# A change to a kernel

A Trainium2 kernel in raw Bass. Each change is traced through the code before it is run; then its result is given, and at the end why.

## The inputs

The reference program's inputs, by name, type and shape:

~~~text
x: float32 [128, 128, 128]
adj: float32 [128, 128, 128]
nodemask: float32 [128, 128]
L0_gnn_W1: float32 [5, 128, 256]
L0_gnn_b1: float32 [5, 256]
L0_gnn_W2: float32 [5, 256, 128]
L0_gnn_b2: float32 [5, 128]
L0_gnn_fusion_w: float32 [5]
L1_gnn_Wq: float32 [128, 128]
L1_gnn_Wk: float32 [128, 128]
L1_gnn_Wv: float32 [128, 128]
L1_gnn_Wo: float32 [128, 128]
L1_gnn_bo: float32 [128]
L2_gnn_W: float32 [128, 128]
L2_gnn_b: float32 [128]
L3_gnn_weight: float32 [5, 128, 128]
L3_gnn_w_ih: float32 [384, 128]
L3_gnn_w_hh: float32 [384, 128]
L3_gnn_b_ih: float32 [384]
L3_gnn_b_hh: float32 [384]
~~~

## The kernel

This version passes the check below. Parts that the changes do not touch are left out, as marked.

~~~python
from contextlib import ExitStack
import concourse.bass as bass
from concourse import mybir
F32 = mybir.dt.float32
ALU = mybir.AluOpType
ACT = mybir.ActivationFunctionType
AX_X = mybir.AxisListType.X
P = 128
GB = 4
NG = 2
W = GB * P
HEADS, DH = 8, 16
NN, NS = 25, 32
GROUPS = [list(range(25)), [0, 1, 2, 3, 4, 5, 6, 7, 8], [0, 9, 10, 11, 12, 13, 14],
          [6, 7, 8, 12, 13, 14], [3, 4, 5, 9, 10, 11]]
NK = len(GROUPS)
LAYERS = 5
LN_EPS, ADJ_EPS = 1e-5, 1e-6
SCALE = float(DH) ** -0.5
PER = dict(
    l0_prep=10 * NG, l0_pow=NG, y_mm=NG, y_t=NG, w1_mm=2 * NG, hid_t=2 * NG, z_mm=2 * NG, z_lo=NG, z_hi=NG,
    o_mm=NG, o_relu=NG, fused=2 * NG, fused_mm=NG, y1=NG,
    ln1=3 * NG, ln1_pow=NG, ln2=3 * NG, ln2_pow=NG, ln3=3 * NG, ln3_pow=NG, x1=NG, x2=NG,
    adjt_mm=NG, adj_t=NG, adj_te=NG, x1t_mm=NG, x1_t=NG, x1_b=NG, k_mm=NG, q_mm=NG, v_mm=NG, k_t=NG, q_t=NG, v_p=NG,
    s_mm=GB * NG, s_max=GB * NG, s_neg=GB * NG, e_act=2 * GB * NG, et_mm=2 * GB * NG, p_t=2 * GB * NG,
    av_mm=GB * NG, o_t=2 * NG, u_mm=2 * NG, den=2 * NG, o_n=2 * NG, ont_mm=2 * NG, on_t=2 * NG, wo_mm=2 * NG, y2=2 * NG,
    deg=3 * NG, deg_pow=NG, dinv=NG, x2t_mm=NG, x2_t=NG, t_mm=NG, t_b=NG, t_d=NG, a_mm=NG, a_relu=NG, y3=NG,
)
PER_GRU = dict(
    a_bin=1, x3=1, x3t_mm=1, h_first=1, h_mm=LAYERS - 1, h_tok=LAYERS - 1,
    agg_mm=LAYERS, agg_t=LAYERS, r_mm=LAYERS, hn_mm=LAYERS, in_mm=LAYERS, zg_mm=LAYERS,
    r_act=LAYERS, u_act=LAYERS, n_act=LAYERS, z_act=LAYERS, rv=LAYERS, rw=LAYERS, hd=LAYERS, he=LAYERS, h_new=LAYERS,
    f_mm=1, y4=1, ln4=3, ln4_pow=1, x4=1,
)
LAG = 3
def attention_steps(half):
    at = (1, half)
    out = [(*at, "x1", 0, 2), (*at, "x1_t", 0, 2), (*at, "qkv", 0, 7)]
    for b in range(GB):
        out += [(*at, "s", b, 4), (*at, "t", b, 3)]
        if b == 2:
            out += [(*at, "on", 0, 2), (*at, "wo", 0, 1)]
        out += [(*at, "a", b, 1)]
        if b == 1:
            out += [(*at, "u", 0, 1)]
    return out + [(*at, "u", 1, 2), (*at, "on", 1, 2), (*at, "wo", 1, 2)]
def first_third_steps(half):
    end, last, start = (1 - half, 1 - half), (2 - half, 1 - half), (0, half)
    return [(*end, "l0_z", 0, 2), (*end, "l0_z", 1, 2), (*end, "l0_out", 0, 2),
            (*last, "x2", 0, 1), (*last, "x2_t", 0, 2), (*last, "l2_t", 0, 4), (*last, "l2_agg", 0, 3),
            (*end, "adj_t", 0, 2), (*end, "l0_add", 0, 3),
            (*start, "l0_prep", 0, 4), (*start, "l0_y", 0, 2), (*start, "l0_hid", 0, 3), (*start, "l0_hid", 1, 3)]
def gated_steps(half):
    this, other, new = (2, half), (3 - half, 1 - half), (2 - half, 1 - half)
    slots = [(*this, 0), (*other, 3), (*this, 1), (*other, 4), (*this, 2)]
    out = []
    for n, (lag, g, layer) in enumerate(slots):
        def step(kind, t):
            return lag, g, kind, layer, t
        if n == 0:
            out += [step("agg", 2)]
        out += [step("r", 2), step("hn", 1)]
        if n + 1 < len(slots):
            nxt = slots[n + 1]
            out += [(*nxt[:2], "turn", nxt[2], 1), step("in", 1), (*nxt[:2], "agg", nxt[2], 1), step("z", 2)]
        else:
            out += [step("in", 1), (*other, "end", 0, 1), (*new, "bin", 0, 0), (*new, "x3", 0, 0), step("z", 2),
                    (*new, "begin", 0, 1), (*other, "out", 0, 0)]
    return out
def body_steps():
    out = []
    for half in range(NG):
        timed = []
        for n, (thread, steps) in enumerate((("A", attention_steps(half)), ("B", first_third_steps(half)), ("R", gated_steps(half)))):
            total, at = sum(s[-1] for s in steps), 0
            for s in steps:
                timed.append((at / total, n, len(timed), thread, s[:-1]))
                at += s[-1]
        out += [(thread, *s) for _, _, _, thread, s in sorted(timed)]
    return out
BODY = body_steps()
SLOTS = [(g, k) for thread, _, g, kind, k in BODY if kind == "agg"]
BEFORE = {slot: SLOTS[n - 1] for n, slot in enumerate(SLOTS)}
LAG_OF = {(g, k): lag for thread, lag, g, kind, k in BODY if kind == "agg"}
def gnn_stack_kernel(nc, x, adj, nodemask, W1, b1, W2, b2, fusion_w, Wq, Wk, Wv, Wo, bo, L2W, L2b,
                     Wl, w_ih, w_hh, b_ih, b_hh, out):
    NB = x.shape[0]
    ITERS = NB // (GB * NG)
    with ExitStack() as ctx:
        def sb(name, shape, dt=F32):
            return ctx.enter_context(nc.sbuf_tensor(name, shape, dt))
        def sem(name):
            return ctx.enter_context(nc.semaphore(name))
        S = {name: sem(name) for name in PER}
        SG = {name: [sem(f"{name}_g{g}") for g in range(NG)] for name in PER_GRU}
        consts_ready, w_in, w_prep, w_mm, w_evac = (sem(n) for n in ("consts_ready", "w_in", "w_prep", "w_mm", "w_evac"))
        wait_over = sem("wait_over")
        w_exp, w_pool = sem("w_exp"), sem("w_pool")
        x_in = [sem(f"x_in{g}") for g in range(NG)]
        small_in = [sem(f"small_in{g}") for g in range(NG)]
        adj_in = [sem(f"adj_in{g}") for g in range(NG)]
        adjr_in = [sem(f"adjr_in{g}") for g in range(NG)]
        km_in = [sem(f"km_in{g}") for g in range(NG)]
        out_done = [sem(f"out_done{g}") for g in range(NG)]
        def wait(eng, name, it, k):
            eng.wait_ge(S[name], it * PER[name] + k)
        def wait_g(eng, name, g, it, k):
            eng.wait_ge(SG[name][g], it * PER_GRU[name] + k)
        def passed(eng):
            eng.sem_inc(wait_over, 1)
        def program(eng, steps):
            def iteration(it, some):
                for thread, lag, g, kind, k in BODY:
                    if not some or 0 <= it - lag < ITERS:
                        steps(it - lag, g, kind, k)
            for it in range(LAG):
                iteration(it, True)
            with eng.Fori(LAG, ITERS) as it:
                iteration(it, False)
            for it in range(ITERS, ITERS + LAG):
                iteration(it, True)
        ident = sb("ident", [P, P])
        ident_small = sb("ident_small", [P, NS])
        member = sb("member", [P, NK, NS])
        member_p = sb("member_p", [P, NK])
        member_x = sb("member_x", [P, NK, NS])
        half_neg = sb("half_neg", [P, NK])
# ... lines 128 to 172 left out
        rs = [[sb(f"rs_{g}{j}", [P, GB]) for j in range(3)] for g in range(NG)]
        x1 = [sb("x1", [P, GB, P])] * NG
        x1b = [sb("x1b", [P, GB, P])] * NG
        x2 = [sb("x2", [P, GB, P])] * NG
        y2 = [sb(f"y2_{g}", [P, GB, P]) for g in range(NG)]
        y3 = [sb(f"y3_{g}", [P, GB, P]) for g in range(NG)]
        adjT = [sb(f"adjT_{g}", [P, GB, P]) for g in range(NG)]
# ... lines 180 to 202 left out
        x3 = [sb(f"x3_{g}", [P, GB, P]) for g in range(NG)]
# ... lines 204 to 206 left out
        agg = [sb(f"agg_{g}", [P, W]) for g in range(NG)]
# ... lines 208 to 218 left out
        def bank(name):
            return ctx.enter_context(nc.psum_tensor(name, [P, 512], F32))
        S0, S1, M0, M1, M2, RT, RA, RB = (bank(n) for n in ("S0", "S1", "M0", "M1", "M2", "RT", "RA", "RB"))
        def cols(t):
            return t[:, :, :].rearrange("p b d -> p (b d)")
        def per_graph(v):
            return v.unsqueeze(2).broadcast_to([P, GB, P])
# ... lines 226 to 228 left out
        WEIGHT_DMAS = 5 + 1 + 1 + 1 + 1 + 1 + 2 + 4 + 2 + 1
        block = ctx.enter_context(nc.Block())
        @block.sync
        def _(sp):
# ... lines 233 to 249 left out
            def load_small(g, it, again):
                b0 = it * (NG * GB) + g * GB
                for b in range(GB):
                    if again and b == 0:
                        wait(sp, "y_mm", it - 1, g + 1)
                    sp.dma_start(adjc[g][NS * b:NS * b + NS, :], adj[bass.ds(b0 + b, 1), 0:NS, 0:NS].rearrange("a n d -> (a n) d"))\
                        .then_inc(small_in[g], 16)
                    sp.dma_start(xs[g][NS * b:NS * b + NS, :], x[bass.ds(b0 + b, 1), 0:NS, :].rearrange("a n d -> (a n) d"))\
                        .then_inc(small_in[g], 16)
            def load(g, it, again):
                b0 = it * (NG * GB) + g * GB
                if g:
                    wait(sp, "adj_t", it, g)
                    wait(sp, "deg", it, 3 * g)
                elif again:
                    wait(sp, "adj_t", it - 1, NG)
                    wait(sp, "deg", it - 1, 3 * NG)
                sp.dma_start(adjn[g][:, :, :], ar[:, bass.ds(b0, GB), :]).then_inc(adj_in[g], 16)
                if again:
                    wait(sp, "x1", it - 1, g + 1)
                sp.dma_start(xin[g][:, :, :], xr[:, bass.ds(b0, GB), :]).then_inc(x_in[g], 16)
            def load_again(g, it, again):
                b0 = it * (NG * GB) + g * GB
                if again:
                    wait_g(sp, "a_bin", g, it - 1, 1)
                sp.dma_start(adjr[g][:, :, :], ar[:, bass.ds(b0, GB), :]).then_inc(adjr_in[g], 16)
            def spread_keys(g, it):
                wait(sp, "k_t", it, g + 1)
                for h in range(HEADS):
                    r = slice(DH * h, DH * h + DH)
                    sp.dma_start(km[g][r, :, h, :], kT[g][r, :, :]).then_inc(km_in[g], 16)
            def store(g, it):
                b0 = it * (NG * GB) + g * GB
                wait_g(sp, "x4", g, it, 1)
                sp.dma_start(outr[:, bass.ds(b0, GB), :], x4[g][:, :, :]).then_inc(out_done[g], 16)
            ORDER = [(0, 0, "small"), (1, 0, "keys"), (3, 0, "store"), (2, 1, "again"), (0, 0, "load"),
                     (0, 1, "small"), (1, 1, "keys"), (3, 1, "store"), (1, 0, "again"), (0, 1, "load")]
            def iteration(it, some):
                for lag, g, what in ORDER:
                    if some and not 0 <= it - lag < ITERS:
                        continue
                    n = it - lag
                    again = not (some and n == 0)
                    if what == "keys":
                        spread_keys(g, n)
# ... lines 295 to 298 left out
                    elif what == "again":
                        load_again(g, n, again)
                    else:
                        store(g, n)
            for g in range(NG):
# ... lines 304 to 313 left out
        def _(pool):
            n = [0]
            def after(ins):
                n[0] += 1
                ins.then_inc(w_pool, 1)
                pool.wait_ge(w_pool, n[0])
            after(pool.memset(stage[:, BIAS, :], 0.0))
            after(pool.memset(ident[:, :], 0.0))
            after(pool.affine_select(out=ident[:, :], in_=ident[:, :], compare_op=ALU.not_equal, fill=1.0,
                                     base=0, pattern=[[-1, P]], channel_multiplier=1))
            after(pool.memset(member[:, :, :], 0.0))
            for c, nodes in enumerate(GROUPS):
                a = 0
                while a < len(nodes):
                    b = a
                    while b + 1 < len(nodes) and nodes[b + 1] == nodes[b] + 1:
                        b += 1
                    pool.memset(member[:, c, nodes[a]:nodes[b] + 1], 1.0)
                    a = b + 1
            for t in (nat, hid_t, vp[0], km[0], km[1]):
                after(pool.memset(t[tuple([slice(None)] * len(t.shape))], 0.0))
            pool.memset(vp[0][:, :, :, DH:DH + 1], 1.0)
            pool.memset(half_neg[:, :], -0.5).then_inc(consts_ready, 1)
            def root(v, r):
                return pool.tensor_tensor(r[:, :], v[:, :], half_neg[:, 0:GB], ALU.pow)
            def steps(it, g, kind, k):
                if kind == "l0_prep":
                    wait(pool, "l0_prep", it, 10 * g + 5)
                    pool.tensor_tensor(pow0[:, :], deg0_s[:, :], half_neg[:, :], ALU.pow).then_inc(S["l0_pow"], 1)
                elif kind == "l0_add":
                    wait(pool, "ln1", it, 3 * g + 3)
                    root(ve[g][0], rs[g][0]).then_inc(S["ln1_pow"], 1)
                elif kind == "adj_t":
                    wait(pool, "deg", it, 3 * g + 3)
                    root(deg_s[g], deg_p[g]).then_inc(S["deg_pow"], 1)
                elif kind == "x1":
                    wait(pool, "adj_t", it, g + 1)
                    passed(pool)
                    pool.tensor_scalar(cols(adjTe[g]), cols(adjT[g]), 1.0, ADJ_EPS, ALU.mult, ALU.add).then_inc(S["adj_te"], 1)
                elif kind == "x1_t":
                    wait(pool, "x1", it, g + 1)
                    pool.tensor_tensor(x1b[g][:, :, :], x1[g][:, :, :], bo_row[:, :].unsqueeze(1).broadcast_to([P, GB, P]), ALU.add)\
                        .then_inc(S["x1_b"], 1)
                elif kind == "wo" and k == 1:
                    wait(pool, "ln2", it, 3 * g + 3)
                    root(ve[g][1], rs[g][1]).then_inc(S["ln2_pow"], 1)
                elif kind == "l2_t":
                    wait(pool, "t_b", it, g + 1)
                    wait(pool, "dinv", it, g + 1)
                    pool.tensor_tensor(t_d[:, :, :], t_b[:, :, :], per_graph(dinv[g][:, :]), ALU.mult).then_inc(S["t_d"], 1)
                elif kind == "l2_agg":
                    wait(pool, "ln3", it, 3 * g + 3)
                    root(ve[g][2], rs[g][2]).then_inc(S["ln3_pow"], 1)
                elif kind == "z":
                    wait_g(pool, "n_act", g, it, k + 1)
                    pool.tensor_tensor(hd[g][:, :], hT[g][:, :], nn[g][:, :], ALU.subtract).then_inc(SG["hd"][g], 1)
                elif kind == "end":
                    wait_g(pool, "ln4", g, it, 3)
                    root(ve4[g], rs4[g]).then_inc(SG["ln4_pow"][g], 1)
            program(pool, steps)
        @block.scalar
        def _(act):
# ... lines 376 to 378 left out
            def steps(it, g, kind, k):
                n = GB * g + k
                if kind == "l0_y":
                    wait(act, "y_mm", it, g + 1)
                    act.activation(y_t[:, :, :, :].rearrange("p k b n -> p (k b n)"), M2[:, 0:NK * GB * NN], ACT.Copy).then_inc(S["y_t"], 1)
                elif kind == "l0_hid":
                    wait(act, "w1_mm", it, 2 * g + k + 1)
                    for c in range(NK):
# ... lines 387 to 389 left out
                    ins.then_inc(S["hid_t"], 1)
                elif kind == "l0_z" and k == 1:
                    wait(act, "z_mm", it, 2 * g + 2)
                    act.activation(z_s[:, NK - 1, :], M2[:, 0:P], ACT.Copy).then_inc(S["z_hi"], 1)
                elif kind == "l0_out":
                    wait(act, "o_mm", it, g + 1)
                    for c in range(NK):
                        ins = act.activation(o_r[:, c, :, :].rearrange("p b n -> p (b n)"), M2[:, c * GB * NN:(c + 1) * GB * NN],
                                             ACT.Relu, bias=fusion_b2[:, c:c + 1], scale=fusion[:, c:c + 1])
                    ins.then_inc(S["o_relu"], 1)
                elif kind == "adj_t":
                    wait(act, "adjt_mm", it, g + 1)
                    act.activation(cols(adjT[g]), M2[:, :], ACT.Copy).then_inc(S["adj_t"], 1)
                elif kind == "x1_t":
                    wait(act, "x1t_mm", it, g + 1)
                    act.activation(cols(xT[g]), M0[:, :], ACT.Copy).then_inc(S["x1_t"], 1)
                elif kind == "qkv":
                    wait(act, "k_mm", it, g + 1)
                    act.activation(cols(kT[g]), S0[:, :], ACT.Copy).then_inc(S["k_t"], 1)
                elif kind == "s":
                    wait(act, "s_neg", it, n + 1)
                    for h in range(HEADS):
                        S_ = S0 if h < GB else S1
                        ins = act.activation(e_s[:, h, :], S_[:, (h % GB) * P:(h % GB + 1) * P], ACT.Exp,
                                             bias=s_ng[:, h:h + 1], scale=SCALE)
                        if h % GB == GB - 1:
                            ins.then_inc(S["e_act"], 1)
                elif kind == "a" and k % 2:
                    wait(act, "av_mm", it, n + 1)
                    act.activation(o_ts[:, :, :, :].rearrange("p a h q -> p (a h q)"), M0[:, :], ACT.Copy).then_inc(S["o_t"], 1)
                elif kind == "on":
                    wait(act, "ont_mm", it, 2 * g + k + 1)
                    act.activation(on_ts[:, :, :].rearrange("p a q -> p (a q)"), M0[:, 0:2 * P], ACT.Copy).then_inc(S["on_t"], 1)
                elif kind == "x2_t":
                    wait(act, "x2t_mm", it, g + 1)
                    act.activation(cols(x2T[g]), M2[:, :], ACT.Copy).then_inc(S["x2_t"], 1)
                elif kind == "begin":
                    wait_g(act, "x3t_mm", g, it, 1)
                    act.activation(hT[g][:, :], RT[:, :], ACT.Copy).then_inc(SG["h_first"][g], 1)
# ... lines 429 to 431 left out
                elif kind == "r":
                    wait_g(act, "r_mm", g, it, k + 1)
                    act.activation(tr[g][:, :], RA[:, :], ACT.Tanh, bias=b_rz[:, 0:1], scale=0.5).then_inc(SG["r_act"][g], 1)
                elif kind == "hn":
                    wait_g(act, "hn_mm", g, it, k + 1)
                    act.activation(un[g][:, :], RB[:, :], ACT.Identity, bias=b_hn[:, 0:1]).then_inc(SG["u_act"][g], 1)
                elif kind == "z":
# ... lines 439 to 441 left out
                    act.activation(tz[g][:, :], RB[:, :], ACT.Tanh, bias=b_rz[:, 1:2], scale=0.5).then_inc(SG["z_act"][g], 1)
            program(act, steps)
        @block.vector
        def _(dve):
            n = [0]
            def after(ins):
                n[0] += 1
                ins.then_inc(w_prep, 1)
                dve.wait_ge(w_prep, n[0])
# ... lines 451 to 476 left out
            ins.then_inc(w_evac, 1)
            def moments(at, y, st, m, v):
                for b in range(GB):
                    ins = dve.bn_stats(st[:, b, :], y[:, b, :])
                at(ins, 1)
                passed(dve)
                for b in range(GB):
                    ins = dve.bn_aggr(m[:, b, :], st[:, b, :])
                at(ins, 2)
                at(dve.tensor_scalar(v[:, :], m[:, :, 1], LN_EPS, None, ALU.add), 3)
            def front_norm(it, g, j, y):
                name = f"ln{j}"
                def at(ins, k):
                    ins.then_inc(S[name], 1)
                    if k < 3:
                        wait(dve, name, it, 3 * g + k)
                moments(at, y, stats[j - 1], mv[g][j - 1], ve[g][j - 1])
            def last_norm(it, g):
                def at(ins, k):
                    ins.then_inc(SG["ln4"][g], 1)
                    if k < 3:
                        wait_g(dve, "ln4", g, it, k)
                moments(at, y4[g], stats4[g], mv4[g], ve4[g])
            def normalise(o, y, m, r):
                for b in range(GB):
                    ins = dve.tensor_scalar(o[:, b, :], y[:, b, :], m[:, b, 0:1], r[:, b:b + 1], ALU.subtract, ALU.mult)
                return ins
            def steps(it, g, kind, k):
                n = GB * g + k
                if kind == "l0_prep":
                    done = [10 * g]
                    def then(ins):
                        done[0] += 1
                        ins.then_inc(S["l0_prep"], 1)
                        wait(dve, "l0_prep", it, done[0])
                    dve.wait_ge(small_in[g], (it + 1) * (16 * 2 * GB))
                    then(dve.tensor_tensor(a_i[:, :], adjc[g][:, :], ident_small[:, :], ALU.add))
                    then(dve.tensor_tensor(a_m[:, :, :], member[:, :, :], a_i[:, :].unsqueeze(1).broadcast_to([P, NK, NS]), ALU.mult))
                    then(dve.tensor_reduce(deg0[:, :], a_m[:, :, :], AX_X, ALU.add))
                    then(dve.tensor_scalar(deg0_z[:, :], deg0[:, :], 0.0, None, ALU.is_equal))
                    then(dve.tensor_tensor(deg0_s[:, :], deg0[:, :], deg0_z[:, :], ALU.add))
                    wait(dve, "l0_pow", it, g + 1)
                    then(dve.scalar_tensor_tensor(dinv0[:, :], deg0[:, :], 0.0, pow0[:, :], ALU.not_equal, ALU.mult))
                    then(dve.tensor_tensor(dinv0m[:, :], dinv0[:, :], member_p[:, :], ALU.mult))
                    then(dve.tensor_tensor(a_row[:, :, :], a_i[:, :].unsqueeze(1).broadcast_to([P, NK, NS]),
                                           dinv0m[:, :].unsqueeze(2).broadcast_to([P, NK, NS]), ALU.mult))
                    then(dve.transpose(a_col[:, :, :].rearrange("p k n -> p (k n)"), a_row[:, :, :].rearrange("p k n -> p (k n)")))
                    for q in range(GB):
                        r = slice(NS * q, NS * q + NS)
                        ins = dve.tensor_tensor(nat[r, :, q, :], a_col[r, :, 0:NN],
                                                dinv0m[r, :].unsqueeze(2).broadcast_to([NS, NK, NN]), ALU.mult)
                    then(ins)
                elif kind == "l0_z" and k == 0:
                    wait(dve, "z_mm", it, 2 * g + 1)
                    dve.tensor_copy(z_s[:, 0:GB, :].rearrange("p k d -> p (k d)"), M2[:, :]).then_inc(S["z_lo"], 1)
                elif kind == "l0_out":
                    wait(dve, "o_relu", it, g + 1)
                    dve.tensor_tensor(o_m[:, :, :, :], o_r[:, :, :, :],
                                      member[:, :, 0:NN].unsqueeze(2).broadcast_to([P, NK, GB, NN]), ALU.mult).then_inc(S["fused"], 1)
                    wait(dve, "fused", it, 2 * g + 1)
                    dve.tensor_reduce(f_t[:, :], o_m[:, :, :, :].rearrange("p k b n -> p (b n) k"), AX_X, ALU.add)\
                        .then_inc(S["fused"], 1)
                elif kind == "l0_add":
                    dve.wait_ge(x_in[g], (it + 1) * 16)
                    wait(dve, "fused_mm", it, g + 1)
                    dve.tensor_tensor(xin[g][0:NN, :, :].rearrange("p b d -> p (b d)"), M2[0:NN, :],
                                      xin[g][0:NN, :, :].rearrange("p b d -> p (b d)"), ALU.add).then_inc(S["y1"], 1)
                    wait(dve, "y1", it, g + 1)
                    front_norm(it, g, 1, xin[g])
                elif kind == "adj_t":
                    dve.wait_ge(adj_in[g], (it + 1) * 16)
                    dve.tensor_reduce(deg[g][:, :], adjn[g][:, :, :], AX_X, ALU.add).then_inc(S["deg"], 1)
                    wait(dve, "deg", it, 3 * g + 1)
                    dve.tensor_scalar(deg_z[g][:, :], deg[g][:, :], 0.0, None, ALU.is_equal).then_inc(S["deg"], 1)
                    wait(dve, "deg", it, 3 * g + 2)
                    dve.tensor_tensor(deg_s[g][:, :], deg[g][:, :], deg_z[g][:, :], ALU.add).then_inc(S["deg"], 1)
                elif kind == "x1":
                    wait(dve, "ln1_pow", it, g + 1)
                    normalise(x1[g], xin[g], mv[g][0], rs[g][0]).then_inc(S["x1"], 1)
                elif kind == "x2":
                    wait(dve, "ln2_pow", it, g + 1)
                    normalise(x2[g], y2[g], mv[g][1], rs[g][1]).then_inc(S["x2"], 1)
                    wait(dve, "deg_pow", it, g + 1)
                    dve.scalar_tensor_tensor(dinv[g][:, :], deg[g][:, :], 0.0, deg_p[g][:, :], ALU.not_equal, ALU.mult)\
                        .then_inc(S["dinv"], 1)
                elif kind == "qkv":
                    wait(dve, "q_mm", it, g + 1)
                    dve.tensor_copy(cols(qT[g]), S1[:, :]).then_inc(S["q_t"], 1)
                    wait(dve, "v_mm", it, g + 1)
                    dve.tensor_copy(vp[g][:, :, :, 0:DH], M1[:, :].rearrange("p (b h d) -> p b h d", b=GB, h=HEADS))\
                        .then_inc(S["v_p"], 1)
                elif kind == "s":
                    wait(dve, "s_mm", it, n + 1)
                    dve.tensor_reduce(s_mx[:, 0:GB], S0[:, :].rearrange("p (h k) -> p h k", h=GB), AX_X, ALU.max)
                    dve.tensor_reduce(s_mx[:, GB:HEADS], S1[:, :].rearrange("p (h k) -> p h k", h=GB), AX_X, ALU.max)\
                        .then_inc(S["s_max"], 1)
                    wait(dve, "s_max", it, n + 1)
                    dve.tensor_scalar(s_ng[:, :], s_mx[:, :], -SCALE, None, ALU.mult).then_inc(S["s_neg"], 1)
                elif kind == "t":
                    wait(dve, "adj_te", it, g + 1)
                    for j, S_ in enumerate((S0, S1)):
                        wait(dve, "et_mm", it, 2 * n + j + 1)
                        dve.tensor_tensor(p_s[:, GB * j:GB * j + GB, :], S_[:, :].rearrange("p (h q) -> p h q", h=GB),
                                          adjTe[g][:, k, :].unsqueeze(1).broadcast_to([P, GB, P]), ALU.mult).then_inc(S["p_t"], 1)
                elif kind == "u":
# ... lines 582 to 585 left out
                    dve.tensor_tensor(o_ns[:, :, :, :], o4[:, :, :, 0:DH],
                                      den[:, :, :].unsqueeze(3).broadcast_to([P, 2, HEADS, DH]), ALU.mult).then_inc(S["o_n"], 1)
                elif kind == "wo":
                    wait(dve, "x1_b", it, g + 1)
                    wait(dve, "wo_mm", it, 2 * g + k + 1)
                    dve.tensor_tensor(y2[g][:, 2 * k:2 * k + 2, :].rearrange("p a d -> p (a d)"), M1[:, 0:2 * P],
                                      x1b[g][:, 2 * k:2 * k + 2, :].rearrange("p a d -> p (a d)"), ALU.add).then_inc(S["y2"], 1)
                    if k == 1:
                        wait(dve, "y2", it, 2 * g + 2)
                        front_norm(it, g, 2, y2[g])
                elif kind == "l2_t":
                    wait(dve, "t_mm", it, g + 1)
                    dve.tensor_tensor(t_b[:, :, :], M2[:, :].rearrange("p (b d) -> p b d", b=GB),
                                      l2b_row[:, :].unsqueeze(1).broadcast_to([P, GB, P]), ALU.add).then_inc(S["t_b"], 1)
                elif kind == "l2_agg":
                    wait(dve, "a_mm", it, g + 1)
                    wait(dve, "x2", it, g + 1)
                    dve.scalar_tensor_tensor(a_r[:, :, :], M2[:, :].rearrange("p (b d) -> p b d", b=GB), 0.0,
                                             per_graph(dinv[g][:, :]), ALU.max, ALU.mult).then_inc(S["a_relu"], 1)
                    wait(dve, "a_relu", it, g + 1)
                    dve.tensor_tensor(cols(y3[g]), cols(a_r), cols(x2[g]), ALU.add).then_inc(S["y3"], 1)
                    wait(dve, "y3", it, g + 1)
                    front_norm(it, g, 3, y3[g])
                elif kind == "bin":
                    dve.wait_ge(adjr_in[g], (it + 1) * 16)
                    dve.tensor_scalar(cols(a_bin[g]), cols(adjr[g]), 0.0, None, ALU.not_equal).then_inc(SG["a_bin"][g], 1)
                elif kind == "x3":
                    wait(dve, "ln3_pow", it, g + 1)
                    normalise(x3[g], y3[g], mv[g][2], rs[g][2]).then_inc(SG["x3"][g], 1)
                elif kind == "agg":
                    wait_g(dve, "agg_mm", g, it, k + 1)
                    dve.tensor_copy(agg[g][:, :], RT[:, :]).then_inc(SG["agg_t"][g], 1)
                elif kind == "hn":
                    wait_g(dve, "r_act", g, it, k + 1)
                    wait_g(dve, "u_act", g, it, k + 1)
# ... lines 621 to 646 left out
        def _(pe):
            def turn(o, i, rows=P):
                return pe.transpose(o, i, ident[0:rows, 0:rows])
            pe.wait_ge(consts_ready, 1)
            pe.wait_ge(w_in, 16 * WEIGHT_DMAS)
            banks = [S0, S1, M0, M1, RT]
            for i in range(18):
                ins = turn(banks[i // 4][:, (i % 4) * P:(i % 4 + 1) * P], stage[:, i, :])
                if i % 4 == 3 or i == 17:
                    ins.then_inc(w_mm, 1)
# ... lines 657 to 660 left out
            pe.wait_ge(w_evac, 7)
            def gate(o, l, c, w, g, last):
                if c is not None:
                    ins = pe.matmul(o[:, :], comp[:, l, c * P:(c + 1) * P], agg[g][:, :], start=True, stop=w is None)
                if w is not None:
                    ins = pe.matmul(o[:, :], w, hT[g][:, :], start=c is None, stop=True)
                ins.then_inc(SG[last][g], 1)
            def slot_before(name, it, g, k):
                g2, k2 = BEFORE[g, k]
                back = LAG_OF[g2, k2] - LAG_OF[g, k] + (SLOTS.index((g, k)) == 0)
                if not (isinstance(it, int) and not 0 <= it - back < ITERS):
                    wait_g(pe, name, g2, it - back, k2 + 1)
            def steps(it, g, kind, k):
                n = GB * g + k
                if kind == "l0_y":
                    wait(pe, "l0_prep", it, 10 * g + 10)
                    pe.wait_ge(small_in[g], (it + 1) * (16 * 2 * GB))
                    if not (isinstance(it, int) and it + g == 0):
                        wait(pe, "y1", it + g - 1, 2 - g)
                    pe.matmul(M2[:, 0:NK * GB * NN], xs[g][:, :], nat[:, :, :, :].rearrange("p k b n -> p (k b n)"),
                              start=True, stop=True).then_inc(S["y_mm"], 1)
                elif kind == "l0_hid":
                    if k == 0:
                        wait(pe, "y_t", it, g + 1)
                    else:
                        wait(pe, "hid_t", it, 2 * g + 1)
                    for c in range(NK):
                        ins = pe.matmul(M2[:, c * GB * NN:(c + 1) * GB * NN], W1s[:, c, k * P:(k + 1) * P],
                                        y_t[:, c, :, :].rearrange("p b n -> p (b n)"), start=True, stop=True)
                    ins.then_inc(S["w1_mm"], 1)
                elif kind == "l0_z":
                    if k == 0:
                        wait(pe, "hid_t", it, 2 * g + 2)
                    else:
                        wait(pe, "z_lo", it, g + 1)
                    for c in (range(GB) if k == 0 else [NK - 1]):
                        for h in range(2):
                            ins = pe.matmul(M2[:, (c % GB) * P:(c % GB + 1) * P], hid_t[:, h, c, :, :].rearrange("p b n -> p (b n)"),
                                            W2s[:, c, h, :], start=(h == 0), stop=(h == 1))
                    ins.then_inc(S["z_mm"], 1)
                elif kind == "l0_out":
                    wait(pe, "z_hi", it, g + 1)
                    for c in range(NK):
                        ins = pe.matmul(M2[:, c * GB * NN:(c + 1) * GB * NN], z_s[:, c, :],
                                        nat[:, c, :, :].rearrange("p b n -> p (b n)"), start=True, stop=True)
                    ins.then_inc(S["o_mm"], 1)
                elif kind == "adj_t":
                    pe.wait_ge(adj_in[g], (it + 1) * 16)
                    if isinstance(it, int) and it == 0:
                        wait(pe, "o_relu", it, g + 1)
                    else:
                        wait(pe, "a_relu", it - 1, g + 1)
                    for q in range(GB):
                        ins = turn(M2[:, q * P:(q + 1) * P], adjn[g][:, q, :])
                    ins.then_inc(S["adjt_mm"], 1)
                elif kind == "l0_add":
                    wait(pe, "fused", it, 2 * g + 2)
                    wait(pe, "adj_t", it, g + 1)
                    for q in range(GB):
                        ins = pe.matmul(M2[0:NN, q * P:(q + 1) * P], f_t[:, q * NN:(q + 1) * NN], ident[:, :], start=True, stop=True)
                    ins.then_inc(S["fused_mm"], 1)
                elif kind == "x1_t":
                    wait(pe, "x1", it, g + 1)
                    for q in range(GB):
                        ins = turn(M0[:, q * P:(q + 1) * P], x1[g][:, q, :])
                    ins.then_inc(S["x1t_mm"], 1)
                elif kind == "qkv":
                    wait(pe, "x1_t", it, g + 1)
                    pe.matmul(S0[:, :], wT[:, WK, :], cols(xT[g]), start=True, stop=True).then_inc(S["k_mm"], 1)
                    pe.matmul(S1[:, :], wT[:, WQ, :], cols(xT[g]), start=True, stop=True).then_inc(S["q_mm"], 1)
                    for q in range(GB):
                        ins = pe.matmul(M1[:, q * P:(q + 1) * P], xT[g][:, q, :], wT[:, WV, :], start=True, stop=True)
                    ins.then_inc(S["v_mm"], 1)
                elif kind == "s":
                    if k == 0:
                        wait(pe, "k_t", it, g + 1)
                        wait(pe, "q_t", it, g + 1)
                        pe.wait_ge(km_in[g], (it + 1) * (16 * HEADS))
                    else:
                        wait(pe, "p_t", it, 2 * n)
                    for j, S_ in enumerate((S0, S1)):
                        ins = pe.matmul(S_[:, :], qT[g][:, k, :], km[g][:, k, GB * j:GB * j + GB, :].rearrange("p h k -> p (h k)"),
                                        start=True, stop=True)
                    ins.then_inc(S["s_mm"], 1)
                elif kind == "t":
                    for j, S_ in enumerate((S0, S1)):
                        wait(pe, "e_act", it, 2 * n + j + 1)
                        for h in range(GB):
                            ins = turn(S_[:, h * P:(h + 1) * P], e_s[:, GB * j + h, :])
                        ins.then_inc(S["et_mm"], 1)
                elif kind == "a":
                    if k == 0:
                        wait(pe, "v_p", it, g + 1)
                    if k == 2:
                        wait(pe, "on_t", it, 2 * g + 1)
                    for h in range(HEADS):
                        wait(pe, "p_t", it, 2 * n + h // GB + 1) if h % GB == 0 else None
                        c = (k % 2) * 2 * P + (h // GB) * P
                        r = NS * (h % GB)
                        ins = pe.matmul(M0[r:r + NS, c:c + P], vp[g][:, k, h, :], p_s[:, h, :], start=True, stop=True)
                    ins.then_inc(S["av_mm"], 1)
                elif kind == "u":
                    wait(pe, "o_t", it, 2 * g + k + 1)
                    if k == 0:
                        wait(pe, "v_p", it, g + 1)
                    else:
                        wait(pe, "y2", it, 2 * g + 1)
                    for j in range(4):
                        ins = turn(M1[:, j * P:(j + 1) * P], o_ts[:, j // 2, j % 2, :])
                    ins.then_inc(S["u_mm"], 1)
                elif kind == "on":
                    wait(pe, "o_n", it, 2 * g + k + 1)
                    for j in range(2):
                        ins = turn(M0[:, j * P:(j + 1) * P], o_ns[:, j, :, :].rearrange("p h d -> p (h d)"))
                    ins.then_inc(S["ont_mm"], 1)
                elif kind == "wo":
                    wait(pe, "on_t", it, 2 * g + k + 1)
                    for j in range(2):
                        ins = pe.matmul(M1[:, j * P:(j + 1) * P], on_ts[:, j, :], wT[:, WO, :], start=True, stop=True)
                    ins.then_inc(S["wo_mm"], 1)
                elif kind == "x2_t":
                    wait(pe, "x2", it, g + 1)
                    if not (isinstance(it, int) and it + 1 == ITERS):
                        wait(pe, "o_relu", it + 1, g + 1)
                    for q in range(GB):
                        ins = turn(M2[:, q * P:(q + 1) * P], x2[g][:, q, :])
                    ins.then_inc(S["x2t_mm"], 1)
                elif kind == "l2_t":
                    wait(pe, "x2_t", it, g + 1)
                    for q in range(GB):
                        ins = pe.matmul(M2[:, q * P:(q + 1) * P], x2T[g][:, q, :], wT[:, WL2, :], start=True, stop=True)
                    ins.then_inc(S["t_mm"], 1)
                elif kind == "l2_agg":
                    wait(pe, "t_d", it, g + 1)
                    for q in range(GB):
                        ins = pe.matmul(M2[:, q * P:(q + 1) * P], adjT[g][:, q, :], t_d[:, q, :], start=True, stop=True)
                    ins.then_inc(S["a_mm"], 1)
                elif kind == "begin":
                    wait_g(pe, "x3", g, it, 1)
                    if not (isinstance(it, int) and it + g == 0):
                        wait_g(pe, "agg_t", 1 - g, it + g - 1, 3)
                    for q in range(GB):
# ... lines 803 to 843 left out
_INS = ['x', 'adj', 'nodemask', 'L0_gnn_W1', 'L0_gnn_b1', 'L0_gnn_W2', 'L0_gnn_b2', 'L0_gnn_fusion_w', 'L1_gnn_Wq',
        'L1_gnn_Wk', 'L1_gnn_Wv', 'L1_gnn_Wo', 'L1_gnn_bo', 'L2_gnn_W', 'L2_gnn_b', 'L3_gnn_weight', 'L3_gnn_w_ih',
        'L3_gnn_w_hh', 'L3_gnn_b_ih', 'L3_gnn_b_hh']
def kernel(**inputs):
# ... lines 848 to 853 left out
    for name in _INS:
        a = _np.ascontiguousarray(inputs[name])
        arrays[f"in_{name}_dram"] = a
        args.append(nc.dram_tensor(f"in_{name}_dram", a.shape, _mybir.dt.from_np(a.dtype), kind="ExternalInput").ap())
    args.append(nc.dram_tensor("out_0_dram", inputs["x"].shape, _mybir.dt.float32, kind="ExternalOutput").ap())
# ... lines 859 to 862 left out
~~~

## The check

Each version is built for the chip and then run in the instruction-level simulator with its race detector on. The run must end, and the outputs must be finite and agree with the reference within bounds. A version can fail by a data race, a semaphore race, a deadlock, NaN or inf, wrong values, a read of memory that it has not written, or a refusal by the build. The simulator fills memory that was never written with NaN and refuses most reads of bytes that still belong to an earlier tile. The race detector takes semaphore waits and drains, with what follows from them, as order. Queue order serves between TensorE's matmuls and transposes, except in the row-tile case below; on another engine it does not order a compute instruction's write after an earlier compute instruction's read, whatever the distance. It also counts as data races, when nothing orders them, two engines on one PSUM bank and 32-partition quadrant, reads included; two matmuls from different row tiles of one tiling mode into one bank and quadrant; and two Pool instructions in which different Q7 cores both read or both write the same 16 partitions, the cores being counted from each operand's start partition. A wait on an engine's compute instruction covers its earlier compute instructions. Most reads of SBUF or PSUM bytes last written under another tensor's name are refused, padding included.

## Change 1, to the kernel above

~~~diff
--- before.py
+++ after.py
@@ -33,49 +33,53 @@
     f_mm=1, y4=1, ln4=3, ln4_pow=1, x4=1,
 )
 LAG = 3
+TIMES = dict(
+    A=[1, 2, 7, 4, 4, 1, 4, 4, 1, 1, 4, 4, 2, 1, 1, 4, 4, 1, 2, 2, 2],
+    B=[2, 2, 2, 1, 2, 4, 3, 2, 3, 2, 2, 1, 2, 3, 3],
+    R=[2, 2, 1, 1, 1, 1, 2, 2, 1, 1, 1, 1, 2, 2, 1, 1, 1, 1, 2, 2, 1, 1, 1, 1, 2, 2, 1, 1, 1, 0, 0, 2, 1, 0],
+)
 def attention_steps(half):
     at = (1, half)
-    out = [(*at, "x1", 0, 2), (*at, "x1_t", 0, 2), (*at, "qkv", 0, 7)]
+    out = [(*at, "te", 0), (*at, "x1_t", 0), (*at, "qkv", 0)]
     for b in range(GB):
-        out += [(*at, "s", b, 4), (*at, "t", b, 3)]
+        out += [(*at, "s", b), (*at, "t", b)]
         if b == 2:
-            out += [(*at, "on", 0, 2), (*at, "wo", 0, 1)]
-        out += [(*at, "a", b, 1)]
+            out += [(*at, "on", 0), (*at, "wo", 0)]
+        out += [(*at, "a", b)]
         if b == 1:
-            out += [(*at, "u", 0, 1)]
-    return out + [(*at, "u", 1, 2), (*at, "on", 1, 2), (*at, "wo", 1, 2)]
+            out += [(*at, "u", 0)]
+    return out + [(*at, "u", 1), (*at, "on", 1), (*at, "wo", 1)]
 def first_third_steps(half):
     end, last, start = (1 - half, 1 - half), (2 - half, 1 - half), (0, half)
-    return [(*end, "l0_z", 0, 2), (*end, "l0_z", 1, 2), (*end, "l0_out", 0, 2),
-            (*last, "x2", 0, 1), (*last, "x2_t", 0, 2), (*last, "l2_t", 0, 4), (*last, "l2_agg", 0, 3),
-            (*end, "adj_t", 0, 2), (*end, "l0_add", 0, 3),
-            (*start, "l0_prep", 0, 4), (*start, "l0_y", 0, 2), (*start, "l0_hid", 0, 3), (*start, "l0_hid", 1, 3)]
+    return [(*end, "l0_z", 0), (*end, "l0_z", 1), (*end, "l0_out", 0),
+            (*last, "x2", 0), (*last, "x2_t", 0), (*last, "l2_t", 0), (*last, "l2_agg", 0),
+            (*end, "adj_t", 0), (*end, "l0_add", 0),
+            (*start, "l0_deg", 0), (*end, "x1", 0), (*start, "l0_prep", 0), (*start, "l0_y", 0), (*start, "l0_hid", 0), (*start, "l0_hid", 1)]
 def gated_steps(half):
     this, other, new = (2, half), (3 - half, 1 - half), (2 - half, 1 - half)
     slots = [(*this, 0), (*other, 3), (*this, 1), (*other, 4), (*this, 2)]
     out = []
     for n, (lag, g, layer) in enumerate(slots):
-        def step(kind, t):
-            return lag, g, kind, layer, t
+        def step(kind):
+            return lag, g, kind, layer
         if n == 0:
-            out += [step("agg", 2)]
-        out += [step("r", 2), step("hn", 1)]
+            out += [step("agg")]
+        out += [step("r"), step("hn")]
         if n + 1 < len(slots):
             nxt = slots[n + 1]
-            out += [(*nxt[:2], "turn", nxt[2], 1), step("in", 1), (*nxt[:2], "agg", nxt[2], 1), step("z", 2)]
+            out += [(*nxt[:2], "turn", nxt[2]), step("in"), (*nxt[:2], "agg", nxt[2]), step("z")]
         else:
-            out += [step("in", 1), (*other, "end", 0, 1), (*new, "bin", 0, 0), (*new, "x3", 0, 0), step("z", 2),
-                    (*new, "begin", 0, 1), (*other, "out", 0, 0)]
+            out += [step("in"), (*other, "end", 0), (*new, "bin", 0), (*new, "x3", 0), step("z"),
+                    (*new, "begin", 0), (*other, "out", 0)]
     return out
 def body_steps():
     out = []
     for half in range(NG):
         timed = []
         for n, (thread, steps) in enumerate((("A", attention_steps(half)), ("B", first_third_steps(half)), ("R", gated_steps(half)))):
-            total, at = sum(s[-1] for s in steps), 0
-            for s in steps:
-                timed.append((at / total, n, len(timed), thread, s[:-1]))
-                at += s[-1]
+            times = TIMES[thread]
+            for i, s in enumerate(steps):
+                timed.append((sum(times[:i]) / sum(times), n, i, thread, s))
         out += [(thread, *s) for _, _, _, thread, s in sorted(timed)]
     return out
 BODY = body_steps()
@@ -106,6 +110,9 @@
             eng.wait_ge(S[name], it * PER[name] + k)
         def wait_g(eng, name, g, it, k):
             eng.wait_ge(SG[name][g], it * PER_GRU[name] + k)
+        def wait_before(eng, name, it, g):
+            if not (isinstance(it, int) and it + g == 0):
+                wait(eng, name, it + g - 1, PER[name] // NG * (NG - g))
         def passed(eng):
             eng.sem_inc(wait_over, 1)
         def program(eng, steps):
@@ -337,7 +344,7 @@
             def root(v, r):
                 return pool.tensor_tensor(r[:, :], v[:, :], half_neg[:, 0:GB], ALU.pow)
             def steps(it, g, kind, k):
-                if kind == "l0_prep":
+                if kind == "l0_deg":
                     wait(pool, "l0_prep", it, 10 * g + 5)
                     pool.tensor_tensor(pow0[:, :], deg0_s[:, :], half_neg[:, :], ALU.pow).then_inc(S["l0_pow"], 1)
                 elif kind == "l0_add":
@@ -346,12 +353,13 @@
                 elif kind == "adj_t":
                     wait(pool, "deg", it, 3 * g + 3)
                     root(deg_s[g], deg_p[g]).then_inc(S["deg_pow"], 1)
-                elif kind == "x1":
+                elif kind == "te":
                     wait(pool, "adj_t", it, g + 1)
                     passed(pool)
                     pool.tensor_scalar(cols(adjTe[g]), cols(adjT[g]), 1.0, ADJ_EPS, ALU.mult, ALU.add).then_inc(S["adj_te"], 1)
                 elif kind == "x1_t":
                     wait(pool, "x1", it, g + 1)
+                    wait_before(pool, "y2", it, g)
                     pool.tensor_tensor(x1b[g][:, :, :], x1[g][:, :, :], bo_row[:, :].unsqueeze(1).broadcast_to([P, GB, P]), ALU.add)\
                         .then_inc(S["x1_b"], 1)
                 elif kind == "wo" and k == 1:
@@ -503,18 +511,20 @@
                 return ins
             def steps(it, g, kind, k):
                 n = GB * g + k
-                if kind == "l0_prep":
-                    done = [10 * g]
+                if kind in ("l0_deg", "l0_prep"):
+                    done = [10 * g + (5 if kind == "l0_prep" else 0)]
                     def then(ins):
                         done[0] += 1
                         ins.then_inc(S["l0_prep"], 1)
                         wait(dve, "l0_prep", it, done[0])
+                if kind == "l0_deg":
                     dve.wait_ge(small_in[g], (it + 1) * (16 * 2 * GB))
                     then(dve.tensor_tensor(a_i[:, :], adjc[g][:, :], ident_small[:, :], ALU.add))
                     then(dve.tensor_tensor(a_m[:, :, :], member[:, :, :], a_i[:, :].unsqueeze(1).broadcast_to([P, NK, NS]), ALU.mult))
                     then(dve.tensor_reduce(deg0[:, :], a_m[:, :, :], AX_X, ALU.add))
                     then(dve.tensor_scalar(deg0_z[:, :], deg0[:, :], 0.0, None, ALU.is_equal))
                     then(dve.tensor_tensor(deg0_s[:, :], deg0[:, :], deg0_z[:, :], ALU.add))
+                elif kind == "l0_prep":
                     wait(dve, "l0_pow", it, g + 1)
                     then(dve.scalar_tensor_tensor(dinv0[:, :], deg0[:, :], 0.0, pow0[:, :], ALU.not_equal, ALU.mult))
                     then(dve.tensor_tensor(dinv0m[:, :], dinv0[:, :], member_p[:, :], ALU.mult))
@@ -552,6 +562,8 @@
                     dve.tensor_tensor(deg_s[g][:, :], deg[g][:, :], deg_z[g][:, :], ALU.add).then_inc(S["deg"], 1)
                 elif kind == "x1":
                     wait(dve, "ln1_pow", it, g + 1)
+                    wait_before(dve, "x1t_mm", it, g)
+                    wait_before(dve, "x1_b", it, g)
                     normalise(x1[g], xin[g], mv[g][0], rs[g][0]).then_inc(S["x1"], 1)
                 elif kind == "x2":
                     wait(dve, "ln2_pow", it, g + 1)
@@ -721,6 +733,7 @@
                     ins.then_inc(S["fused_mm"], 1)
                 elif kind == "x1_t":
                     wait(pe, "x1", it, g + 1)
+                    wait_before(pe, "on_t", it, g)
                     for q in range(GB):
                         ins = turn(M0[:, q * P:(q + 1) * P], x1[g][:, q, :])
                     ins.then_inc(S["x1t_mm"], 1)
@@ -728,6 +741,7 @@
                     wait(pe, "x1_t", it, g + 1)
                     pe.matmul(S0[:, :], wT[:, WK, :], cols(xT[g]), start=True, stop=True).then_inc(S["k_mm"], 1)
                     pe.matmul(S1[:, :], wT[:, WQ, :], cols(xT[g]), start=True, stop=True).then_inc(S["q_mm"], 1)
+                    wait_before(pe, "y2", it, g)
                     for q in range(GB):
                         ins = pe.matmul(M1[:, q * P:(q + 1) * P], xT[g][:, q, :], wT[:, WV, :], start=True, stop=True)
                     ins.then_inc(S["v_mm"], 1)
~~~

### Trace

1. Hunks in order.
 - `TIMES` and the step lists: durations leave the tuples. A gets "te" in place of "x1". B gets "l0_deg" and "x1" before "l0_prep".
 - `body_steps`: takes times from the table.
 - `wait_before`: new helper on the `PER` semaphores.
 - Pool: the pow moves to "l0_deg", `adjTe` to "te"; "x1_t" gains a wait on `y2`.
 - DVE: `l0_prep` is split 5 + 5; "x1" gains waits on `x1t_mm` and `x1_b`.
 - PE: "x1_t" waits on `on_t` before M0; "qkv" waits on `y2` before M1.

2. Do the table lengths match the steps? A: 3 + 3 (b=0) + 4 (b=1, with u) + 5 (b=2, with on, wo) + 3 + 3 = 21 steps; `TIMES["A"]` has 21 entries, sum 56. B: 15 steps, 15 entries, sum 34. R: 1 + 4·6 + 9 = 34 steps, 34 entries. Tuples are now (lag, g, kind, k), as `for thread, lag, g, kind, k in BODY` unpacks. Agrees.

3. Where does x1 fall? B starts are 0, 2, 4, 6, 7, 9, 13, 16, 18 (l0_add), 21 (l0_deg), 23 (x1), 25 (l0_prep). So x1 is at 23/34 = 0.676. In A, x1_t is at 1/56, on 0 at 37/56 = 0.661, wo 0 at 39/56 = 0.696. In half 0 x1 serves (n-1, 1) while A works on (n-1, 0); in half 1 it serves (n, 0) while A works on (n-1, 1). Thus x1 is made in the half before its attention.

4. Counts of `wait_before`. For g=1: iteration `it`, `PER // 2 * 1`. For `x1t_mm` and `x1_b` (PER 2) that is it·2 + 1; for `y2` and `on_t` (PER 4) it·4 + 2. For g=0: iteration it-1, full PER, so 2 or 4. These are exactly the previous half's totals. First trips: (0,0) skips; (0,1) waits for 1, or 2; (1,0) waits for 2, or 4. In the Fori, it starts at 3 and n = it - 1 or it, at least 2, so the unguarded wait is valid. At the tail, it = ITERS, half 0 has x1 for (ITERS-1, 1) and half 1's (ITERS, 0) is filtered out by `0 <= it - lag < ITERS`.

5. `x1` is one buffer, `[sb("x1", ...)] * NG`. Can x1 for (n-1,1) overwrite (n-1,0) while it is being read? The printed readers are PE's turns in "x1_t" and Pool's `x1b` add. DVE waits on `x1t_mm` and `x1_b` of (n-1,0) first. The residual at wo reads `x1b`, so it is not hit by being later than x1. The two waits close this, and `x1_b` itself follows the earlier x1 write, so the write after write is ordered too.

6. `x1b` is also shared. Pool now writes it as soon as x1 is ready, perhaps with DVE still in the old wo. `wait_before(pool, "y2", ...)` requires both y2 increments of the previous half, the last readers of `x1b`. Ordered.

7. M0: x1_t's turns may now start early. The previous writers and readers of M0 are av_mm with o_t, and ont_mm with on_t. The wait for on_t's second count of the previous half implies ont_mm k=1, o_n, u_mm and both o_t. Nothing of ACT's is still reading the bank.

8. S0 and S1: k_mm and q_mm have no added wait. Could the earlier half's `p_t` reads by DVE overlap? PE has waited on `on_t` k=1, which follows ont_mm, which waited on o_n, a DVE instruction later than the p_t of b=3. ACT's exps precede et_mm, which precedes p_t. Covered through the chain. `e_s`, `p_s`, `qT`, `xT` and `kT` have their old readers behind the same chain (the key DMAs through the `km_in` wait at s 0), whether or not the unseen allocations share them.

9. M1: v_mm could overwrite the u or wo results. Readers are the o_n step and the y2 add; `wait_before(pe, "y2", ...)` stands directly before the M1 loop. The same wait puts v_mm, hence the `vp` copy, after old av_mm reads. Closed.

10. `adjTe` in "te": Pool waits only on `adj_t`. Whether the buffer is shared is on an unseen line. Pool's previous-half "wo" k=1 waited on ln2, which DVE raises after every p_t of that half, and te sorts first in its half. An old reader cannot remain either way.

11. The l0 split. In "l0_deg" `done` starts at 10g and reaches 10g+5; Pool waits for 10g+5 and raises `l0_pow`. In "l0_prep" it starts at 10g+5 and has five `then` calls: dinv0, dinv0m, a_row, a_col, nat. The end is 10g+10, as l0_y expects. `a_i`, `deg0` and `pow0` are untouched by x1 between the two, and `pow0`'s next writer waits behind DVE's own waited steps. Fine.

12. Same-engine write after read on DVE: x1 reads `mv[g][0]`, which the next iteration's bn_aggr rewrites, and queue order does not serve. Between them DVE waits on x1_b of (n,g) (at "wo" and at the following x1), and Pool raised that after waiting on x1. `rs[g][0]` is rewritten after a later ln1. `xin[g]` is reloaded only after SP's wait on `x1`. Ordered.

13. Deadlock? Each new wait points to an earlier BODY step: x1t_mm and x1_b at 1/56 of the same half, y2 and on_t in the previous half, l0_pow in l0_deg, ln1_pow in l0_add. SP: load(n,0) needs deg(n-1) and x1(n-1,0), both before half 1 of n, where l0_add (n,0) wants it; keys(n-1,1) needs k_t early in half 1, with x1(n-1,1) made in half 0. small(n,1) precedes those keys in `ORDER`. No cycle.

14. Did the old x1 order something else? M2's steps carry their own waits (y1, a_relu, o_relu, adj_t), unchanged. Some gated lines of DVE and PE `steps` are left out; their visible waits (such as `agg_t` and `agg_mm`) do not rest on x1.

15. Weighing: no fault found. The riskiest new access is the early write of shared `x1`, with the early M0, S0 and S1 writes behind it; `wait_before(dve, "x1_b", it, g)` and `wait_before(pe, "on_t", it, g)` close them. A pass is expected, with the unseen lines as remaining risk.

Verdict before the run: it passes the check (chance of passing: 88 in 100).

### Result

The version passed the check.

## Why change 1 passed

A near version failed with a data race:

~~~text
PsumBankConflict: PSUM bank conflict (core 0): PE WRITE(M1) and the earlier DVE READ(M1) both use PSUM bank 3, partitions 0-31, and nothing orders them: the earlier instruction is DVE instruction #130 and engine PE is only synchronized with DVE instructions through #129.
Prior Instruction I-2077 : DVE TensorTensor wait:S[wo_mm]>=2 out=[dt.float32@y2_0_set+256:[[512, 128], [1, 256]]] in=[dt.float32@M1_set:[[512, 128], [1, 256]], dt.float32@x1b_set+256:[[512, 128], [1, 256]]] op=AluOpType.add  update:S[y2]++1
[cut]
~~~

From that version to this one:

~~~diff
--- before.py
+++ after.py
@@ -111,4 +111,7 @@
         def wait_g(eng, name, g, it, k):
             eng.wait_ge(SG[name][g], it * PER_GRU[name] + k)
+        def wait_before(eng, name, it, g):
+            if not (isinstance(it, int) and it + g == 0):
+                wait(eng, name, it + g - 1, PER[name] // NG * (NG - g))
         def passed(eng):
             eng.sem_inc(wait_over, 1)
@@ -357,4 +360,5 @@
                 elif kind == "x1_t":
                     wait(pool, "x1", it, g + 1)
+                    wait_before(pool, "y2", it, g)
                     pool.tensor_tensor(x1b[g][:, :, :], x1[g][:, :, :], bo_row[:, :].unsqueeze(1).broadcast_to([P, GB, P]), ALU.add)\
                         .then_inc(S["x1_b"], 1)
@@ -559,4 +563,6 @@
                 elif kind == "x1":
                     wait(dve, "ln1_pow", it, g + 1)
+                    wait_before(dve, "x1t_mm", it, g)
+                    wait_before(dve, "x1_b", it, g)
                     normalise(x1[g], xin[g], mv[g][0], rs[g][0]).then_inc(S["x1"], 1)
                 elif kind == "x2":
@@ -728,4 +734,5 @@
                 elif kind == "x1_t":
                     wait(pe, "x1", it, g + 1)
+                    wait_before(pe, "on_t", it, g)
                     for q in range(GB):
                         ins = turn(M0[:, q * P:(q + 1) * P], x1[g][:, q, :])
@@ -735,4 +742,5 @@
                     pe.matmul(S0[:, :], wT[:, WK, :], cols(xT[g]), start=True, stop=True).then_inc(S["k_mm"], 1)
                     pe.matmul(S1[:, :], wT[:, WQ, :], cols(xT[g]), start=True, stop=True).then_inc(S["q_mm"], 1)
+                    wait_before(pe, "y2", it, g)
                     for q in range(GB):
                         ins = pe.matmul(M1[:, q * P:(q + 1) * P], xT[g][:, q, :], wT[:, WV, :], start=True, stop=True)
~~~

The pass rests on moving "x1" out of thread A without losing an order it carried. In the passing kernel DVE reached "x1" of a half after the previous half's "wo" reads, so PE's `wait(pe, "x1", it, g + 1)` covered those reads of M1: a wait on an engine's compute instruction covers its earlier compute instructions (check text). Now "x1" stands at 23/34 = 0.676 of the half before its attention, ahead of "wo" 0 at 39/56 = 0.696 and of "wo" 1. The `x1` wait no longer implies them.

The near version shows the loss. Its DVE instruction reads M1 into `y2_0` with `wait:S[wo_mm]>=2`: "wo" k=1 of (0, 0). PE is synchronized only through #129, and the read is #130. The PE write is not identified; it is likely `v_mm` of (0, 1).

Here `wait_before(pe, "y2", it, g)` stands directly before the M1 loop. For (0, 1) it waits for 0·4 + 2 = 2, which both "wo" reads of (0, 0) raise. For (1, 0) it waits for 4. The deciding rule, two engines on one PSUM bank and quadrant unordered, comes from the message and the check; the Trainium skill's PSUM page states the same hazard. The other added waits repeat orders that printed waits already give. PE's "wo" k=1 has waited on the same `on_t` count, and Pool's "wo" k=1 on `ln2`, which DVE raises after the y2 adds. DVE's "qkv" wait on `v_mm` covers `x1t_mm`, and its `ln1_pow` wait in "x1" covers Pool's earlier `x1_b`.

On a chip. No chip run of this version is shown, and a pass in the simulator leaves that open.

The trace in hindsight. Step 9 decided it: it names the y2 add as a reader of M1 and closes it with the wait before the M1 loop, the pair that the near version's message points to. Step 4's counts recompute: 1 and 2 for (0, 1), 2 and 4 for (1, 0).

Step 6 is wrong that Pool may write `x1b` with DVE still in the old "wo": Pool's "wo" k=1 has by then waited on that half's `ln2`, as step 10 itself says. Steps 5, 7 and 15 credit the `x1t_mm`, `x1_b` and `on_t` waits with orders that hold, but that other printed waits already give.

Step 15 ranks the early `x1`, M0, S0 and S1 writes as riskiest, while the run shown failed on M1. Steps 8 and 10 touch allocations, and step 14 gated lines, that are left out. The pass settles, for the simulator, the open doubts about those lines.

To carry over. When a producer step is moved earlier on an in-order queue, list the reads that its semaphore also covered for its waiters; here PE's `x1` wait had covered the previous half's M1 reads, and a wait on `y2` replaces it.
